# Ordering the first adj_lo slot 1 write after the last readers of h1_now in a two-pass GNN kernel written with explicit semaphores

A Trainium2 kernel in raw Bass, reviewed for correctness before it was run.

## The reference

~~~python
import numpy as np
import jax
import jax.numpy as jnp
def _softmax(x, axis=-1):
    return jax.nn.softmax(x, axis=axis)
def _gelu(x):
    return jax.nn.gelu(x, approximate=True)
def _silu(x):
    return jax.nn.silu(x)
def _sigmoid(x):
    return jax.nn.sigmoid(x)
def _layernorm(x, axis=-1, eps=1e-05):
    m = jnp.mean(x, axis=axis, keepdims=True)
    v = jnp.var(x, axis=axis, keepdims=True)
    return (x - m) / jnp.sqrt(v + eps)
def _scatter_add(tgt, idx, src, axis=0):
    return tgt.at[idx].add(src)
def _segment_sum(src, seg, n):
    return jax.ops.segment_sum(src, seg, n)
kernel_name = 'mk_adj_preln_d2_adj_r2_bf4812'
def setup_inputs(seed: int=0):
    np.random.seed(seed)
    _w = jnp.asarray
    def _rec_inputs():
        import jax
        import jax.numpy as jnp
        _gk = jax.random.key(seed)
        x = -0.0005207 + 1.001 * jax.random.normal(jax.random.fold_in(_gk, 1), (8192, 128), jnp.float32)
        _a = jax.random.bernoulli(jax.random.fold_in(_gk, 2), 0.00195312, (8192, 8192))
        _a = jnp.logical_or(_a, jnp.swapaxes(_a, -1, -2))
        _a = jnp.logical_or(_a, jnp.eye(8192, dtype=bool))
        _af = _a.astype(jnp.float32)
        _af = _af * jax.random.uniform(jax.random.fold_in(_gk, 3), (8192, 8192), jnp.float32, 0.05, 1)
        adj = _af
        return (x, adj)
    x, adj = _rec_inputs()
    def _L0_gnn_setup():
        import jax, jax.numpy as jnp
        import numpy as np
        ALPHA = 0.1
        N, F = (8192, 128)
        key = jax.random.key(seed)
        k1, k2, k3 = jax.random.split(key, 3)
        x = jax.random.normal(k1, (N, F), dtype=jnp.float32)
        adj = jax.random.uniform(k2, (N, N), dtype=jnp.float32)
        h = jax.random.normal(k3, (N, F), dtype=jnp.float32)
        return {'x': x, 'adj': adj, 'h': h}
    _L0_gnn_all = _L0_gnn_setup()
    _L0_gnn_in = {k: v for k, v in _L0_gnn_all.items() if k in ('h',)}
    del _L0_gnn_all
    def _L1_gnn_setup():
        import jax, jax.numpy as jnp
        import numpy as np
        N, DIM = (8192, 128)
        def _gru_cell(x, h, W_ih, W_hh, b_ih, b_hh):
            gi = x @ W_ih.T + b_ih
            gh = h @ W_hh.T + b_hh
            i_r, i_z, i_n = jnp.split(gi, 3, axis=-1)
            h_r, h_z, h_n = jnp.split(gh, 3, axis=-1)
            r = jax.nn.sigmoid(i_r + h_r)
            z = jax.nn.sigmoid(i_z + h_z)
            n = jnp.tanh(i_n + r * h_n)
            return (1.0 - z) * n + z * h
        key = jax.random.key(seed)
        ks = jax.random.split(key, 8)
        states = jax.random.normal(ks[0], (N, DIM), dtype=jnp.float32)
        adj = jax.random.uniform(ks[1], (N, N), dtype=jnp.float32)
        s = 1.0 / np.sqrt(DIM)
        W_msg = jax.random.uniform(ks[2], (DIM, DIM), minval=-s, maxval=s, dtype=jnp.float32)
        b_msg = jax.random.uniform(ks[3], (DIM,), minval=-s, maxval=s, dtype=jnp.float32)
        W_ih = jax.random.uniform(ks[4], (3 * DIM, DIM), minval=-s, maxval=s, dtype=jnp.float32)
        W_hh = jax.random.uniform(ks[5], (3 * DIM, DIM), minval=-s, maxval=s, dtype=jnp.float32)
        b_ih = jax.random.uniform(ks[6], (3 * DIM,), minval=-s, maxval=s, dtype=jnp.float32)
        b_hh = jax.random.uniform(ks[7], (3 * DIM,), minval=-s, maxval=s, dtype=jnp.float32)
        return {'states': states, 'adj': adj, 'W_msg': W_msg, 'b_msg': b_msg, 'W_ih': W_ih, 'W_hh': W_hh, 'b_ih': b_ih, 'b_hh': b_hh}
    _L1_gnn_all = _L1_gnn_setup()
    _L1_gnn_in = {k: v for k, v in _L1_gnn_all.items() if k in ('W_msg', 'b_msg', 'W_ih', 'W_hh', 'b_ih', 'b_hh')}
    del _L1_gnn_all
    return {'x': x, 'adj': adj, 'L0_gnn_h': _L0_gnn_in['h'], 'L1_gnn_W_msg': _L1_gnn_in['W_msg'], 'L1_gnn_b_msg': _L1_gnn_in['b_msg'], 'L1_gnn_W_ih': _L1_gnn_in['W_ih'], 'L1_gnn_W_hh': _L1_gnn_in['W_hh'], 'L1_gnn_b_ih': _L1_gnn_in['b_ih'], 'L1_gnn_b_hh': _L1_gnn_in['b_hh']}
def reference(x, adj, L0_gnn_h, L1_gnn_W_msg, L1_gnn_b_msg, L1_gnn_W_ih, L1_gnn_W_hh, L1_gnn_b_ih, L1_gnn_b_hh):
    import jax
    import jax.numpy as jnp
    def _L0_gnn_ref(x, adj, h):
        import jax, jax.numpy as jnp
        import numpy as np
        ALPHA = 0.1
        N, F = (8192, 128)
        return (1.0 - ALPHA) * (adj @ x) + ALPHA * h
    def _L1_gnn_ref(states, adj, W_msg, b_msg, W_ih, W_hh, b_ih, b_hh):
        import jax, jax.numpy as jnp
        import numpy as np
        N, DIM = (8192, 128)
        def _gru_cell(x, h, W_ih, W_hh, b_ih, b_hh):
            gi = x @ W_ih.T + b_ih
            gh = h @ W_hh.T + b_hh
            i_r, i_z, i_n = jnp.split(gi, 3, axis=-1)
            h_r, h_z, h_n = jnp.split(gh, 3, axis=-1)
            r = jax.nn.sigmoid(i_r + h_r)
            z = jax.nn.sigmoid(i_z + h_z)
            n = jnp.tanh(i_n + r * h_n)
            return (1.0 - z) * n + z * h
        agg = adj @ states
        msg = jax.nn.relu(agg @ W_msg.T + b_msg)
        return _gru_cell(msg, states, W_ih, W_hh, b_ih, b_hh)
    h = jnp.maximum(_layernorm(x, axis=-1), 0.0)
    x = x + _L0_gnn_ref(h, adj, L0_gnn_h)
    h = jnp.maximum(_layernorm(x, axis=-1), 0.0)
    x = x + _L1_gnn_ref(h, adj, L1_gnn_W_msg, L1_gnn_b_msg, L1_gnn_W_ih, L1_gnn_W_hh, L1_gnn_b_ih, L1_gnn_b_hh)
    return x
_drawn_inputs = setup_inputs
def setup_inputs(seed=0):
    import zlib
    import numpy as np
    out = dict(_drawn_inputs(seed))
    spreads = {}
    factors = {'L0_gnn_h': 3.516,
     'L1_gnn_b_msg': 55.502,
     'L1_gnn_W_hh': 3.674,
     'L1_gnn_b_ih': 22.98,
     'L1_gnn_b_hh': 30.311}
    for name, (base, spread) in spreads.items():
        noise = np.random.default_rng([zlib.crc32(name.encode()), seed]).standard_normal(out[name].shape)
        drawn = base * np.exp(spread * noise) if base else spread * noise
        out[name] = jnp.asarray(drawn.astype(out[name].dtype))
    for name, factor in factors.items():
        out[name] = (out[name] * factor).astype(out[name].dtype)
    return out
~~~

## The kernel before

This version failed with a data race:

~~~text
RaceCondition: Single-core race (core 0)
WRITE(adj_lo_56) without proper synchronization with prior op READ(h1_now_57) which is DVE instruction #223, but this WRITE is only synchronized with DVE instructions through #222.
Prior Instruction I-2784 : DVE TensorTensor wait:S[h_hi_ready]>=15 out=[dt.float32r@h1_lo_50_set+7168:[[8192, 128], [1, 512]]] in=[dt.float32@h1_now_57_set:[[1024, 128], [1, 512]], dt.float32@h1_hi_49_set+7168:[[8192, 128], [1, 512]]] op=AluOpType.subtract  update:S[h_ready]++1
Current Instruction I-2798 : DVE TensorTensor wait:S[hi_ready]>=4 out=[dt.float32r@adj_lo_56_set+3072:[[4096, 128], [1, 1024]]] in=[dt.float32@raw_54_set+3072:[[8192, 128], [1, 1024]], dt.float32@adj_hi_55_set+3072:[[4096, 128], [1, 1024]]] op=AluOpType.subtract  update:S[lo_ready]++1
~~~

~~~python
from contextlib import ExitStack
import concourse.bass as bass
from concourse import mybir
FP32 = mybir.dt.float32
FP32R = mybir.dt.float32r
ALU = mybir.AluOpType
ACT = mybir.ActivationFunctionType
P = 128
N = 8192
CH = 512
JT = 4
NC = N // CH
GW = JT * CH
RAW = 4
SPL = 2
XS = 8
HT = JT // 2
HALF = HT * CH
NH = 2 * SPL
HW = JT * P
NA = NC * NC
NB = NC * (NC + 1) // 2
ALPHA = 0.1
EPS = 1e-5
MSG, I_R, I_Z, I_N, H_R, H_Z, H_N = range(7)
def gnn_program(nc, adj, x_rows, x_cols, h_cols, weights, biases, identity, out):
    x2_spill = nc.dram_tensor("x2_spill", (NC, P, CH), FP32).ap()
    part_spill = nc.dram_tensor("part_spill", (NC, P, CH), FP32).ap()
    ctx = ExitStack()
    with ctx:
        at = [-(-nc.sbuf_base // 64) * 64]
        def place(name, shape, dtype=FP32, offset=None):
            size = 4
            for n in shape[1:]:
                size *= n
            if offset is None:
                offset, at[0] = at[0], at[0] + -(-size // 64) * 64
            return nc.alloc_sbuf_tensor_at(name, shape, dtype, offset=offset)
        h1_at = at[0]
        h1_hi = place("h1_hi", [P, NC, HW], FP32R)
        h1_lo = place("h1_lo", [P, NC, HW], FP32R)
        h2_hi = place("h2_hi", [P, NC, HW], FP32R)
        h2_lo_at = at[0]
        h2_lo = place("h2_lo", [P, NC, HW], FP32R)
        x_in = place("x_in", [P, NC, HW], offset=h2_lo_at)
        raw = place("raw", [P, RAW, GW])
        adj_hi = place("adj_hi", [P, SPL, GW], FP32R)
        adj_lo_at = at[0]
        adj_lo = place("adj_lo", [P, SPL, GW], FP32R)
        h1_now = place("h1_now", [P, 2, HW], offset=adj_lo_at + 4 * (SPL * GW - 2 * HW))
        ident = place("ident", [P, P])
        bias = place("bias", [P, 7])
        gate_bias = place("gate_bias", [P, 2])
        parts = place("parts", [P, 2, JT, 6])
        moments = place("moments", [P, 2, JT, 2])
        var_eps = place("var_eps", [P, 2, JT])
        rstd = place("rstd", [P, 2, JT])
        power = place("power", [P, JT])
        epsilon = place("epsilon", [P, JT])
        tenth = place("tenth", [P, 1])
        carrier = place("carrier", [P, 1])
        act_carrier = place("act_carrier", [P, 1])
        xc_in = place("xc_in", [P, CH])
        hc_in = place("hc_in", [P, CH])
        x_mix = place("x_mix", [P, CH])
        x2 = place("x2", [P, CH])
        normed = place("normed", [P, HW])
        part_out = place("part_out", [P, CH])
        assert at[0] <= nc.sbuf_usable_end
        at[0] = h1_at
        w_raw = place("w_raw", [P, 7, P])
        w_hi = place("w_hi", [P, 7, P], FP32R)
        w_lo = place("w_lo", [P, 7, P], FP32R)
        part_in = place("part_in", [P, CH])
        agg = place("agg", [P, CH])
        agg_hi = place("agg_hi", [P, CH], FP32R)
        agg_lo = place("agg_lo", [P, CH], FP32R)
        msg = place("msg", [P, CH])
        msg_hi = place("msg_hi", [P, CH], FP32R)
        msg_lo = place("msg_lo", [P, CH], FP32R)
        h2_sum = place("h2_sum", [P, HW])
        state = place("state", [P, CH])
        state_hi = place("state_hi", [P, CH], FP32R)
        state_lo = place("state_lo", [P, CH], FP32R)
        reset = place("reset", [P, CH])
        update = place("update", [P, CH])
        new = place("new", [P, CH])
        pre_a = place("pre_a", [P, CH])
        pre_b = place("pre_b", [P, CH])
        diff = place("diff", [P, CH])
        mixed = place("mixed", [P, CH])
        gru = place("gru", [P, CH])
        x2_in = place("x2_in", [P, CH])
        result = place("result", [P, CH])
        assert at[0] <= h1_at + 2 * 4 * NC * HW
        def bank(name, shape):
            return ctx.enter_context(nc.psum_tensor(name, shape, FP32))
        acc = bank("acc", [P, 2 * CH])
        acc2 = bank("acc2", [P, CH])
        turned = bank("turned", [P, CH])
        g_r = bank("g_r", [P, CH])
        g_z = bank("g_z", [P, CH])
        g_in = bank("g_in", [P, CH])
        g_hn = bank("g_hn", [P, CH])
        def sem(name):
            return ctx.enter_context(nc.semaphore(name))
        x_landed = [sem(f"x_landed{i}") for i in range(XS)]
        raw_landed = [sem(f"raw_landed{i}") for i in range(RAW)]
        const_landed = sem("const_landed")
        cols_landed = sem("cols_landed")
        cols_used = sem("cols_used")
        power_set = sem("power_set")
        hi_ready = sem("hi_ready")
        lo_ready = sem("lo_ready")
        adj_used = sem("adj_used")
        parts_ready = sem("parts_ready")
        moments_ready = sem("moments_ready")
        eps_added = sem("eps_added")
        rstd_ready = sem("rstd_ready")
        h1_now_ready = sem("h1_now_ready")
        normed_ready = sem("normed_ready")
        h_hi_ready = sem("h_hi_ready")
        h_ready = sem("h_ready")
        mix_half = sem("mix_half")
        mix_ready = sem("mix_ready")
        x2_ready = sem("x2_ready")
        x2_stored = sem("x2_stored")
        x2_turned = sem("x2_turned")
        part_ready = sem("part_ready")
        part_stored = sem("part_stored")
        w_landed = sem("w_landed")
        w_hi_ready = sem("w_hi_ready")
        w_ready = sem("w_ready")
        bias_ready = sem("bias_ready")
        part_landed = sem("part_landed")
        sum_ready = sem("sum_ready")
        state_turned = sem("state_turned")
        state_out = sem("state_out")
        state_hi_ready = sem("state_hi_ready")
        state_ready = sem("state_ready")
        agg_out = sem("agg_out")
        agg_hi_ready = sem("agg_hi_ready")
        agg_ready = sem("agg_ready")
        msg_done = sem("msg_done")
        msg_out = sem("msg_out")
        msg_hi_ready = sem("msg_hi_ready")
        msg_ready = sem("msg_ready")
        gates_done = sem("gates_done")
        reset_ready = sem("reset_ready")
        update_ready = sem("update_ready")
        pre_a_ready = sem("pre_a_ready")
        pre_ready = sem("pre_ready")
        new_ready = sem("new_ready")
        diff_ready = sem("diff_ready")
        mixed_ready = sem("mixed_ready")
        gru_ready = sem("gru_ready")
        x2_landed = sem("x2_landed")
        result_ready = sem("result_ready")
        out_stored = sem("out_stored")
        def row(t, k):
            return t[k] if isinstance(k, int) else t[bass.ds(k, 1)].rearrange("o p n -> (o p) n")
        def group(table, k):
            return table[:, k, :] if isinstance(k, int) else table[:, bass.ds(k, 1), :].rearrange("p o n -> p (o n)")
        def row_of(eng, turn):
            r = (turn // 2 + (turn % 2) * (NC - 1 - 2 * (turn // 2))) % NC
            return r if isinstance(turn, int) else eng.snap(r)
        def rows_of_pass_b(eng, name, split, first, second, third):
            last = eng.alloc_register(name + "_last")
            before = eng.alloc_register(name + "_before")
            first_at = eng.alloc_register(name + "_first_at")
            second_at = eng.alloc_register(name + "_second_at")
            third_at = eng.alloc_register(name + "_third_at")
            for register, value in ((last, 0), (before, 0), (first_at, NC), (second_at, NB), (third_at, NB)):
                eng.reg_mov(register, value)
            with eng.Fori(0, NB // RAW) as m4:
                for u in range(RAW):
                    m = RAW * m4 + u
                    split(m, u)
                    with eng.If(m == eng.snap(second_at)):
                        second(last, before)
                    with eng.If(m == eng.snap(third_at)):
                        third(last, before)
                        eng.reg_mov(before, eng.snap(last))
                        eng.reg_mov(last, eng.snap(last) + 1)
                    with eng.If(m == eng.snap(first_at)):
                        first(last, before, m)
                        blocks = eng.snap(NC - row_of(eng, eng.snap(last) + 1))
                        eng.reg_mov(second_at, m + 2 - (blocks < 2))
                        eng.reg_mov(third_at, m + 3 - (blocks < 2) - (blocks < 3))
                        eng.reg_mov(first_at, m + blocks)
        block = ctx.enter_context(nc.Block())
        @block.sync
        def _(sp):
            def load_x(q):
                sp.dma_start(x_in[:, q, :], x_rows[q]).then_inc(x_landed[q % XS], 16)
            def load_block(c, q):
                before = NC * c + q - RAW
                if isinstance(c, int):
                    if 0 <= before < NC:
                        sp.wait_ge(adj_used, 2 * (before + 1))
                    if before >= NC:
                        sp.wait_ge(lo_ready, 2 * (before - NC + 1))
                else:
                    sp.wait_ge(lo_ready, 2 * (before - NC + 1))
                sp.dma_start(raw[:, q % RAW, :], adj[NC * c + NC - 1 - q]).then_inc(raw_landed[q % RAW], 16)
            def load_cols(c):
                if not isinstance(c, int):
                    sp.wait_ge(mix_ready, c)
                sp.dma_start(xc_in[:, :], row(x_cols, c)).then_inc(cols_landed, 16)
                sp.dma_start(hc_in[:, :], row(h_cols, c)).then_inc(cols_landed, 16)
            def store_x2(k):
                sp.wait_ge(x2_ready, k + 1)
                sp.dma_start(row(x2_spill, k), x2[:, :]).then_inc(x2_stored, 16)
            def store_part(k):
                sp.wait_ge(part_ready, k)
                sp.dma_start(row(part_spill, k), part_out[:, :]).then_inc(part_stored, 16)
            for q in range(4):
                load_x(q)
            for q in range(NC):
                load_block(0, q)
                if q + 4 < NC:
                    load_x(q + 4)
            load_cols(0)
            sp.dma_start(ident[:, :], identity).then_inc(const_landed, 16)
            sp.dma_start(bias[:, :], biases).then_inc(const_landed, 16)
            def chunk(c):
                for q in range(NC):
                    load_block(c, q)
                    if q == 6:
                        store_x2(c - 1)
                        if not isinstance(c, int):
                            store_part(c - 1)
                    if q == 8:
                        load_cols(c)
            chunk(1)
            with sp.Fori(2, NC) as c:
                chunk(c)
            block_reg = sp.alloc_register("block_reg")
            left_reg = sp.alloc_register("left_reg")
            turn_reg = sp.alloc_register("turn_reg")
            sp.reg_mov(block_reg, 0)
            sp.reg_mov(left_reg, NC)
            sp.reg_mov(turn_reg, 0)
            def load_next(m, u):
                sp.wait_ge(lo_ready, 2 * (NA - NC + m - RAW + 1))
                sp.dma_start(raw[:, u, :], row(adj, sp.snap(block_reg))).then_inc(raw_landed[u], 16)
                sp.reg_mov(block_reg, sp.snap(block_reg) + 1)
                sp.reg_mov(left_reg, sp.snap(left_reg) - 1)
                with sp.If(sp.snap(left_reg) == 0):
                    turn = sp.snap(turn_reg) + 1
                    sp.reg_mov(turn_reg, turn)
                    r = row_of(sp, turn)
                    sp.reg_mov(block_reg, NC * r)
                    sp.reg_mov(left_reg, NC - r)
            for u in range(RAW):
                load_next(u, u)
            store_x2(NC - 1)
            store_part(NC - 1)
            sp.wait_ge(adj_used, 2 * NA)
            sp.dma_start(w_raw[:, :, :], weights).then_inc(w_landed, 16)
            with sp.Fori(1, NB // RAW) as m4:
                for u in range(RAW):
                    load_next(RAW * m4 + u, u)
        @block.gpsimd
        def _(pool):
            pool.memset(power[:, :], -0.5).then_inc(power_set, 1)
            pool.memset(epsilon[:, :], EPS).then_inc(power_set, 1)
            pool.memset(tenth[:, :], ALPHA).then_inc(power_set, 1)
            def inverse_deviation(n, b):
                pool.wait_ge(moments_ready, n + 1)
                pool.tensor_tensor(var_eps[:, b, :], moments[:, b, :, 1], epsilon[:, :], ALU.add).then_inc(eps_added, 1)
                pool.wait_ge(eps_added, n + 1)
                pool.tensor_tensor(rstd[:, b, :], var_eps[:, b, :], power[:, :], ALU.pow).then_inc(rstd_ready, 1)
            def mix(c):
                if not isinstance(c, int):
                    pool.wait_ge(x2_ready, c)
                pool.wait_ge(cols_landed, 32 * (c + 1))
                pool.tensor_tensor(x_mix[:, :], hc_in[:, :], tenth[:, 0:1].to_broadcast([P, CH]), ALU.mult)\
                    .then_inc(mix_half, 1)
                pool.wait_ge(mix_half, c + 1)
                pool.tensor_tensor(x_mix[:, :], x_mix[:, :], xc_in[:, :], ALU.add).then_inc(mix_ready, 1)
            pool.wait_ge(power_set, 3)
            for q in range(NC):
                inverse_deviation(q, q % 2)
            mix(0)
            with pool.Fori(1, NC) as c:
                inverse_deviation(NC + c - 1, 0)
                mix(c)
            inverse_deviation(2 * NC - 1, 0)
            pool.wait_ge(adj_used, 2 * NA)
            pool.memset(part_in[:, :], 0.0).then_inc(part_landed, 16)
            pool.memset(result[:, :], 0.0).then_inc(out_stored, 16)
            pool.wait_ge(h_ready, 2 * NC)
            def sum_state(k):
                r = row_of(pool, k)
                hi = group(h2_hi, r).bitcast(FP32)
                lo = group(h2_lo, r).bitcast(FP32)
                if not isinstance(k, int):
                    pool.wait_ge(state_turned, k)
                pool.tensor_tensor(h2_sum[:, :], hi, lo, ALU.add).then_inc(sum_ready, 1)
            def add_x2(k):
                pool.wait_ge(x2_landed, 16 * (k + 1))
                pool.wait_ge(out_stored, 16 * (k + 1))
                pool.wait_ge(gru_ready, k + 1)
                pool.tensor_tensor(result[:, :], gru[:, :], x2_in[:, :], ALU.add).then_inc(result_ready, 1)
            sum_state(0)
            sum_state(1)
            with pool.Fori(2, NC) as k:
                sum_state(k)
                add_x2(k - 2)
            add_x2(NC - 2)
            add_x2(NC - 1)
        @block.scalar
        def _(act):
            def hi_part(g, slot, turn):
                act.wait_ge(raw_landed[slot], 16 * turn)
                for h in range(2):
                    if not isinstance(g, int) or g >= NC + SPL:
                        act.wait_ge(adj_used, 2 * (g - SPL) + h + 1)
                    half = slice(h * HALF, (h + 1) * HALF)
                    act.activation(adj_hi[:, slot % SPL, half], raw[:, slot, half], ACT.Copy).then_inc(hi_ready, 1)
            def h1_hi_part(q):
                act.wait_ge(normed_ready, q + 1)
                if q >= 2:
                    act.wait_ge(adj_used, 2 * (q - 1))
                    act.wait_ge(h_ready, q - 1)
                act.activation(h1_now[:, q % 2, :], normed[:, :], ACT.Relu).then_inc(h1_now_ready, 1)
                act.wait_ge(h1_now_ready, q + 1)
                act.activation(h1_hi[:, q, :], h1_now[:, q % 2, :], ACT.Copy).then_inc(h_hi_ready, 1)
            def h_hi(n, table, k):
                act.wait_ge(normed_ready, n + 1)
                to = table[:, k, :] if isinstance(k, int) else \
                    table[:, bass.ds(k, 1), :].rearrange("p o n -> p (o n)")
                act.activation(to, normed[:, :], ACT.Relu).then_inc(h_hi_ready, 1)
            def part_evac(k):
                act.wait_ge(adj_used, 2 * NC * (k + 1))
                if not isinstance(k, int) or k > 1:
                    act.wait_ge(part_stored, 16 * (k - 1))
                act.activation(part_out[:, :], acc2[:, :], ACT.Copy).then_inc(part_ready, 1)
            for q in range(NC):
                h1_hi_part(q)
            def chunk(c):
                for q in range(NC):
                    hi_part(NC * c + q, q % RAW, (NC // RAW) * c + q // RAW + 1)
                    if q == 0:
                        if isinstance(c, int):
                            if c >= 2:
                                part_evac(c - 1)
                        else:
                            part_evac(c - 1)
                    if q == (1 if isinstance(c, int) else 3):
                        h_hi(NC + c - 1, h2_hi, c - 1)
            chunk(1)
            chunk(2)
            with act.Fori(3, NC) as c:
                chunk(c)
            part_evac(NC - 1)
            h_hi(2 * NC - 1, h2_hi, NC - 1)
            act.wait_ge(x2_stored, 16 * NC)
            act.wait_ge(part_stored, 16 * (NC - 1))
            act.wait_ge(w_landed, 16)
            act.activation(w_hi[:, :, :], w_raw[:, :, :], ACT.Copy).then_inc(w_hi_ready, 1)
            def load_part(k):
                r = row_of(act, k)
                act.dma_start(part_in[:, :], row(part_spill, r)).then_inc(part_landed, 16)
            def load_x2(k):
                r = row_of(act, k)
                act.dma_start(x2_in[:, :], row(x2_spill, r)).then_inc(x2_landed, 16)
            def store_result(k):
                r = row_of(act, k)
                act.wait_ge(result_ready, k + 1)
                act.dma_start(row(out, r), result[:, :]).then_inc(out_stored, 16)
            def agg_part(k):
                act.wait_ge(agg_out, k + 1)
                act.activation(agg_hi[:, :], agg[:, :], ACT.Copy).then_inc(agg_hi_ready, 1)
            def msg_part(k):
                act.wait_ge(msg_done, k + 1)
                act.activation(msg[:, :], acc2[:, :], ACT.Relu, bias=bias[:, MSG:MSG + 1]).then_inc(msg_out, 1)
                act.wait_ge(msg_out, k + 1)
                act.activation(msg_hi[:, :], msg[:, :], ACT.Copy).then_inc(msg_hi_ready, 1)
            def sigmoids(k):
                act.wait_ge(gates_done, k + 1)
                act.activation(reset[:, :], g_r[:, :], ACT.Sigmoid, bias=gate_bias[:, 0:1]).then_inc(reset_ready, 1)
                act.activation(update[:, :], g_z[:, :], ACT.Sigmoid, bias=gate_bias[:, 1:2]).then_inc(update_ready, 1)
            def new_state(k):
                act.wait_ge(pre_ready, k + 1)
                act.activation(new[:, :], pre_b[:, :], ACT.Tanh, bias=bias[:, I_N:I_N + 1]).then_inc(new_ready, 1)
                act.wait_ge(diff_ready, k + 1)
                act.activation(act_carrier[:, :], tenth[:, :], ACT.Copy)
            def state_part(k):
                act.wait_ge(state_turned, k + 1)
                act.activation(state[:, :], turned[:, :], ACT.Copy).then_inc(state_out, 1)
                act.activation(state_hi[:, :], turned[:, :], ACT.Copy).then_inc(state_hi_ready, 1)
            stored = act.alloc_register("act_stored")
            act.reg_mov(stored, 0)
            def first(last, before, m):
                with act.If(act.snap(last) >= 1):
                    msg_part(act.snap(before))
                agg_part(act.snap(last))
                load_part(act.snap(last) + 1)
            def second(last, before):
                with act.If(act.snap(last) >= 2):
                    store_result(act.snap(stored))
                    act.reg_mov(stored, act.snap(stored) + 1)
                with act.If(act.snap(last) >= 1):
                    load_x2(act.snap(before))
                    sigmoids(act.snap(before))
            def third(last, before):
                with act.If(act.snap(last) >= 1):
                    new_state(act.snap(before))
                state_part(act.snap(last))
            rows_of_pass_b(act, "act", lambda m, u: hi_part(NA + m, u, (NA + m - u) // RAW + 1), first, second, third)
            msg_part(NC - 2)
            agg_part(NC - 1)
            store_result(NC - 3)
            load_x2(NC - 2)
            sigmoids(NC - 2)
            new_state(NC - 2)
            state_part(NC - 1)
            msg_part(NC - 1)
            store_result(NC - 2)
            load_x2(NC - 1)
            sigmoids(NC - 1)
            new_state(NC - 1)
            store_result(NC - 1)
            act.wait_ge(out_stored, 16 * (NC + 1))
        @block.vector
        def _(dve):
            def lo_part(g, slot):
                for h in range(2):
                    if isinstance(g, int) and g == NC + SPL - 1 and h == 1:
                        dve.wait_ge(adj_used, 2 * NC)
                    dve.wait_ge(hi_ready, 2 * (g - NC) + h + 1)
                    half = slice(h * HALF, (h + 1) * HALF)
                    dve.tensor_tensor(adj_lo[:, slot % SPL, half], raw[:, slot, half],
                                      adj_hi[:, slot % SPL, half].bitcast(FP32), ALU.subtract).then_inc(lo_ready, 1)
            def statistics(n, rows, b):
                for t in range(JT):
                    last = dve.bn_stats(parts[:, b, t, :], rows[:, t * P:(t + 1) * P])
                last.then_inc(parts_ready, 1)
                dve.wait_ge(parts_ready, n + 1)
                dve.memset(carrier[:, :], 0.0)
                for t in range(JT):
                    last = dve.bn_aggr(moments[:, b, t, :], parts[:, b, t, :])
                last.then_inc(moments_ready, 1)
            def normalise(n, rows, b):
                if isinstance(n, int) and 0 < n < NC:
                    dve.wait_ge(h1_now_ready, n)
                elif not isinstance(n, int) or n:
                    dve.wait_ge(h_ready, n)
                dve.wait_ge(rstd_ready, n + 1)
                for t in range(JT):
                    last = dve.tensor_scalar(normed[:, t * P:(t + 1) * P], rows[:, t * P:(t + 1) * P],
                                             moments[:, b, t, 0:1], rstd[:, b, t:t + 1], ALU.subtract, ALU.mult)
                last.then_inc(normed_ready, 1)
            def h_lo(n, hi_table, lo_table, k):
                dve.wait_ge(h_hi_ready, n + 1)
                if isinstance(k, int):
                    hi, lo = hi_table[:, k, :], lo_table[:, k, :]
                else:
                    hi = hi_table[:, bass.ds(k, 1), :].rearrange("p o n -> p (o n)")
                    lo = lo_table[:, bass.ds(k, 1), :].rearrange("p o n -> p (o n)")
                dve.scalar_tensor_tensor(lo, normed[:, :], 0.0, hi.bitcast(FP32), ALU.max, ALU.subtract)\
                    .then_inc(h_ready, 1)
            def statistics_x(q):
                dve.wait_ge(x_landed[q % XS], 16 * (q // XS + 1))
                statistics(q, x_in[:, q, :], q % 2)
            def h1_lo_part(q):
                dve.wait_ge(h_hi_ready, q + 1)
                dve.tensor_tensor(h1_lo[:, q, :], h1_now[:, q % 2, :], h1_hi[:, q, :].bitcast(FP32), ALU.subtract)\
                    .then_inc(h_ready, 1)
            statistics_x(0)
            statistics_x(1)
            normalise(0, x_in[:, 0, :], 0)
            for q in range(NC):
                if q + 1 < NC:
                    normalise(q + 1, x_in[:, q + 1, :], (q + 1) % 2)
                if q + 2 < NC:
                    statistics_x(q + 2)
                h1_lo_part(q)
            def x2_evac(k):
                dve.wait_ge(adj_used, 2 * NC * (k + 1))
                dve.wait_ge(mix_ready, k + 1)
                if not isinstance(k, int) or k:
                    dve.wait_ge(x2_stored, 16 * k)
                src = acc[:, CH * (k % 2):CH * (k % 2) + CH] if isinstance(k, int) else \
                    acc[:, bass.ds(CH * (k % 2), CH)]
                dve.scalar_tensor_tensor(x2[:, :], src, 1.0 - ALPHA, x_mix[:, :], ALU.mult, ALU.add)\
                    .then_inc(x2_ready, 1)
            def x2_statistics(k):
                dve.wait_ge(x2_turned, k + 1)
                statistics(NC + k, turned[:, :], 0)
            def chunk(c):
                early = isinstance(c, int)
                for q in range(NC):
                    lo_part(NC * c + q, q % RAW)
                    if q == 0:
                        x2_evac(c - 1)
                    if q == 1:
                        x2_statistics(c - 1)
                    if q == (1 if early else 2):
                        normalise(NC + c - 1, turned[:, :], 0)
                    if q == (1 if early else 3):
                        h_lo(NC + c - 1, h2_hi, h2_lo, c - 1)
            chunk(1)
            chunk(2)
            with dve.Fori(3, NC) as c:
                chunk(c)
            x2_evac(NC - 1)
            x2_statistics(NC - 1)
            normalise(2 * NC - 1, turned[:, :], 0)
            h_lo(2 * NC - 1, h2_hi, h2_lo, NC - 1)
            dve.wait_ge(const_landed, 32)
            dve.tensor_tensor(gate_bias[:, :], bias[:, I_R:I_Z + 1], bias[:, H_R:H_Z + 1], ALU.add)\
                .then_inc(bias_ready, 1)
            dve.wait_ge(w_hi_ready, 1)
            dve.tensor_tensor(w_lo[:, :, :], w_raw[:, :, :], w_hi[:, :, :].bitcast(FP32), ALU.subtract)\
                .then_inc(w_ready, 1)
            def agg_evac(k, blocks_done):
                dve.wait_ge(adj_used, 2 * blocks_done)
                if isinstance(k, int):
                    src = acc[:, CH * (k % 2):CH * (k % 2) + CH]
                else:
                    src = acc[:, bass.ds(CH * (k % 2), CH)]
                dve.wait_ge(part_landed, 16 * (k + 1))
                dve.tensor_tensor(agg[:, :], src, part_in[:, :], ALU.add).then_inc(agg_out, 1)
                dve.wait_ge(agg_hi_ready, k + 1)
                dve.tensor_tensor(agg_lo[:, :], agg[:, :], agg_hi[:, :].bitcast(FP32), ALU.subtract)\
                    .then_inc(agg_ready, 1)
            def msg_split(k):
                dve.wait_ge(msg_hi_ready, k + 1)
                dve.tensor_tensor(msg_lo[:, :], msg[:, :], msg_hi[:, :].bitcast(FP32), ALU.subtract)\
                    .then_inc(msg_ready, 1)
            def new_input(k):
                dve.wait_ge(reset_ready, k + 1)
                dve.scalar_tensor_tensor(pre_a[:, :], g_hn[:, :], bias[:, H_N:H_N + 1], reset[:, :],
                                         ALU.add, ALU.mult).then_inc(pre_a_ready, 1)
                dve.wait_ge(pre_a_ready, k + 1)
                dve.tensor_tensor(pre_b[:, :], pre_a[:, :], g_in[:, :], ALU.add).then_inc(pre_ready, 1)
            def combine(k):
                dve.wait_ge(new_ready, k + 1)
                dve.tensor_tensor(diff[:, :], state[:, :], new[:, :], ALU.subtract).then_inc(diff_ready, 1)
                dve.wait_ge(diff_ready, k + 1)
                dve.wait_ge(update_ready, k + 1)
                dve.tensor_tensor(mixed[:, :], diff[:, :], update[:, :], ALU.mult).then_inc(mixed_ready, 1)
                dve.wait_ge(mixed_ready, k + 1)
                dve.tensor_tensor(gru[:, :], mixed[:, :], new[:, :], ALU.add).then_inc(gru_ready, 1)
            def state_split(k):
                dve.wait_ge(state_hi_ready, k + 1)
                dve.tensor_tensor(state_lo[:, :], state[:, :], state_hi[:, :].bitcast(FP32), ALU.subtract)\
                    .then_inc(state_ready, 1)
            def first(last, before, m):
                with dve.If(dve.snap(last) >= 1):
                    msg_split(dve.snap(before))
                agg_evac(dve.snap(last), NA + m)
            def second(last, before):
                with dve.If(dve.snap(last) >= 1):
                    new_input(dve.snap(before))
            def third(last, before):
                with dve.If(dve.snap(last) >= 1):
                    combine(dve.snap(before))
                state_split(dve.snap(last))
            rows_of_pass_b(dve, "dve", lambda m, u: lo_part(NA + m, u), first, second, third)
            msg_split(NC - 2)
            agg_evac(NC - 1, NA + NB)
            new_input(NC - 2)
            combine(NC - 2)
            state_split(NC - 1)
            msg_split(NC - 1)
            new_input(NC - 1)
            combine(NC - 1)
        @block.tensor
        def _(pe):
            def product(to, w_hi, w_lo, m_hi, m_lo, start):
                pe.matmul(to, w_hi, m_hi, start=start, stop=False, skip_group_check=True)
                pe.matmul(to, w_lo, m_hi, start=False, stop=False, skip_group_check=True)
                return pe.matmul(to, w_hi, m_lo, start=False, stop=False, skip_group_check=True)
            def aggregate(to, hi_table, lo_table, q, h, moving, start):
                for t in range(h * HT, (h + 1) * HT):
                    tile = slice(t * P, (t + 1) * P)
                    last = product(to, hi_table[:, q, tile], lo_table[:, q, tile], *moving(t), start and t == 0)
                return last
            def static_slot(slot):
                return lambda t: (adj_hi[:, slot, t * CH:(t + 1) * CH], adj_lo[:, slot, t * CH:(t + 1) * CH])
            def turn(src, ready, count, done):
                pe.wait_ge(ready, count)
                for t in range(JT):
                    last = pe.transpose(turned[:, t * P:(t + 1) * P], src[:, t * P:(t + 1) * P], ident[:, :])
                last.then_inc(done, 1)
            for q in range(NC):
                pe.wait_ge(h1_now_ready, q + 1)
                pe.wait_ge(raw_landed[q % RAW], 16 * (q // RAW + 1))
                for t in range(JT):
                    last = pe.matmul(acc[:, 0:CH], h1_now[:, q % 2, t * P:(t + 1) * P],
                                     raw[:, q % RAW, t * CH:(t + 1) * CH],
                                     start=q == 0 and t == 0, stop=False, skip_group_check=True)
                    if t % HT == HT - 1:
                        last.then_inc(adj_used, 1)
            pe.wait_ge(h_ready, NC)
            pe.wait_ge(const_landed, 32)
            with pe.Fori(1, NC) as c:
                bank1 = pe.snap(CH * (c % 2))
                def layer1(q, h):
                    return aggregate(acc[:, bass.ds(bank1, CH)], h1_hi, h1_lo, q, h, static_slot(q % SPL), q == 0)
                def layer2(q, h):
                    return aggregate(acc2[:, :], h2_hi, h2_lo, q, h, static_slot(q % SPL), q == 0)
                for h in range(2):
                    pe.wait_ge(lo_ready, 2 * NC * (c - 1) + h + 1)
                    layer1(0, h)
                turn(x2, x2_ready, c, x2_turned)
                with pe.If(c >= 2):
                    pe.wait_ge(part_ready, c - 1)
                pe.wait_ge(h_ready, NC + 1)
                for h in range(2):
                    layer2(0, h).then_inc(adj_used, 1)
                for q in range(1, NC):
                    for h in range(2):
                        pe.wait_ge(lo_ready, 2 * (NC * (c - 1) + q) + h + 1)
                        with pe.If(c > q):
                            if not h:
                                pe.wait_ge(h_ready, NC + q + 1)
                            layer2(q, h)
                        layer1(q, h).then_inc(adj_used, 1)
            turn(x2, x2_ready, NC, x2_turned)
            def gates(k):
                pe.wait_ge(state_ready, k + 1)
                for to, w in ((g_r, H_R), (g_z, H_Z), (g_hn, H_N)):
                    product(to[:, :], w_hi[:, w, :], w_lo[:, w, :], state_hi[:, :], state_lo[:, :], True)
                pe.wait_ge(msg_ready, k + 1)
                for to, w in ((g_r, I_R), (g_z, I_Z), (g_in, I_N)):
                    last = product(to[:, :], w_hi[:, w, :], w_lo[:, w, :], msg_hi[:, :], msg_lo[:, :], w == I_N)
                last.then_inc(gates_done, 1)
            def message(k):
                pe.wait_ge(agg_ready, k + 1)
                product(acc2[:, :], w_hi[:, MSG, :], w_lo[:, MSG, :], agg_hi[:, :], agg_lo[:, :], True)\
                    .then_inc(msg_done, 1)
            def turn_state(k):
                turn(h2_sum, sum_ready, k + 1, state_turned)
            pe.wait_ge(part_ready, NC - 1)
            done_reg = pe.alloc_register("pe_done")
            last_reg = pe.alloc_register("pe_last")
            before_reg = pe.alloc_register("pe_before")
            pe.reg_mov(done_reg, 0)
            pe.reg_mov(last_reg, 0)
            pe.reg_mov(before_reg, 0)
            with pe.Fori(0, NC) as turn_no:
                r = row_of(pe, turn_no)
                done = pe.snap(done_reg)
                acc_at = pe.snap(CH * (turn_no % 2))
                slots = [pe.snap(GW * ((done // 2 + i) % 2)) for i in range(2)]
                def block_of(q):
                    j = NC - 1 - q
                    pe.wait_ge(h_ready, NC + q + 1)
                    hi, lo = (a[:, :, :].rearrange("p s n -> p (s n)") for a in (adj_hi, adj_lo))
                    at = slots[j % 2]
                    for h in range(2):
                        pe.reg_mov(done_reg, pe.snap(done_reg) + 1)
                        pe.wait_ge(lo_ready, 2 * (NA - NC) + pe.snap(done_reg))
                        aggregate(acc[:, bass.ds(acc_at, CH)], h2_hi, h2_lo, q, h,
                                  lambda t: (hi[:, bass.ds(at + t * CH, CH)], lo[:, bass.ds(at + t * CH, CH)]), j == 0)\
                            .then_inc(adj_used, 1)
                block_of(NC - 1)
                with pe.If(turn_no >= 1):
                    with pe.If(turn_no >= 2):
                        gates(pe.snap(before_reg))
                    pe.wait_ge(w_ready, 1)
                    message(pe.snap(last_reg))
                    turn_state(pe.snap(last_reg))
                for q in range(NC - 2, -1, -1):
                    with pe.If(r <= q):
                        block_of(q)
                pe.reg_mov(before_reg, pe.snap(last_reg))
                pe.reg_mov(last_reg, turn_no)
            gates(NC - 2)
            message(NC - 1)
            turn_state(NC - 1)
            gates(NC - 1)
def kernel(x, adj, L0_gnn_h, L1_gnn_W_msg, L1_gnn_b_msg, L1_gnn_W_ih, L1_gnn_W_hh, L1_gnn_b_ih, L1_gnn_b_hh):
    import numpy as np
    import concourse.bacc as bacc
    from concourse.bass_utils import run_bass_kernel_spmd
    a = np.asarray
    blocks = a(adj).reshape(NC, CH, NC, JT, P).transpose(0, 2, 4, 3, 1)[:, ::-1].reshape(NA, P, GW)
    arrays = {
        "adj_in": blocks,
        "x_rows_in": a(x).reshape(NC, JT, P, P).transpose(0, 2, 1, 3).reshape(NC, P, HW),
        "x_cols_in": a(x).reshape(NC, CH, P).transpose(0, 2, 1),
        "h_cols_in": a(L0_gnn_h).reshape(NC, CH, P).transpose(0, 2, 1),
        "weights_in": np.concatenate([a(L1_gnn_W_msg), a(L1_gnn_W_ih), a(L1_gnn_W_hh)], 0).reshape(7, P, P).transpose(2, 0, 1),
        "biases_in": np.concatenate([a(L1_gnn_b_msg), a(L1_gnn_b_ih), a(L1_gnn_b_hh)], 0).reshape(7, P).transpose(1, 0),
        "identity_in": np.eye(P, dtype=np.float32),
    }
    arrays = {name: np.ascontiguousarray(v) for name, v in arrays.items()}
    nc = bacc.Bacc("TRN2", target_bir_lowering=False, num_devices=1)
    args = [nc.dram_tensor(name, v.shape, FP32, kind="ExternalInput").ap() for name, v in arrays.items()]
    out = nc.dram_tensor("out_cols", (NC, P, CH), FP32, kind="ExternalOutput").ap()
    gnn_program(nc, *args, out)
    r = run_bass_kernel_spmd(nc, [arrays], core_ids=[0])
    return np.ascontiguousarray(a(r.results[0]["out_cols"]).transpose(0, 2, 1).reshape(N, P))
~~~

## The change

The kernel runs two graph layers over an 8192×8192 adjacency. Chunk 0 uses plain fp32 matmuls on `raw` and `h1_now`. Later chunks split operands into fp32r high and low parts, start layer 2 early, and leave the remaining blocks and the GRU to a second pass. `h1_now` shares its bytes with the second half of slot 1 of `adj_lo` to save SBUF. The change makes the first DVE write into that half wait on `h_ready` as well as `adj_used`, so every split of layer 1's features has finished reading `h1_now`.

~~~diff
--- before.py
+++ after.py
@@ -429,8 +429,9 @@
             def lo_part(g, slot):
                 for h in range(2):
                     if isinstance(g, int) and g == NC + SPL - 1 and h == 1:
                         dve.wait_ge(adj_used, 2 * NC)
+                        dve.wait_ge(h_ready, NC)
                     dve.wait_ge(hi_ready, 2 * (g - NC) + h + 1)
                     half = slice(h * HALF, (h + 1) * HALF)
                     dve.tensor_tensor(adj_lo[:, slot % SPL, half], raw[:, slot, half],
                                       adj_hi[:, slot % SPL, half].bitcast(FP32), ALU.subtract).then_inc(lo_ready, 1)
~~~

## The check

The check is the build for the chip, then a run in the instruction-level simulator with its race detector on. The run must end, and the outputs must be finite and agree with the reference within bounds. The ways it can end:

A. it passes
B. a data race: two accesses to the same memory (SBUF, PSUM or DRAM) that nothing orders, a PSUM bank conflict among them
C. a semaphore race: a wait that different increments can meet, or an increment or clear that is not ordered with a wait and can change what the wait sees
D. deadlock or hang: instructions wait on each other for ever, whether the build finds the cycle, the simulator stops, or the run times out
E. NaN or inf turns up in an output or on the way
F. wrong values: finite, but they differ from the reference by more than the check allows
G. a read of memory that was never written or still holds another tile's data, or an access out of bounds
H. the build refuses the kernel: no space, an operand or instruction that the hardware rules do not allow, or a check of the builder such as low-precision accumulation
I. the chip stops the program with an error

## The review, before the run

**The changed place.** `h1_now` starts 4·(4096−1024) bytes into `adj_lo`, so it covers elements 3072–4095. That is exactly slot 1, half 1, first written by `lo_part` at g = 17, h = 1.
- `h1_lo_part` adds one to `h_ready` for each of 16 groups. `dve.wait_ge(h_ready, NC)` therefore covers the reads of both h1_now buffers, including the q = 14 read the detector named.
- ACT's copy out of `h1_now` is covered because each `h1_lo_part` waits on `h_hi_ready`. PE's reads are covered by `adj_used >= 32`.
- All 16 increments come earlier in the DVE stream, so the new wait cannot deadlock. The reported race is closed.

**First pass, safe.**
- `adj_used`: 32 after chunk 0, then two per block. `hi_part` waits for `2 * (g - SPL) + h + 1`, the matching half of block g−2. `lo_part` inherits this through `hi_ready`.
- `raw`: reload waits on `adj_used` for blocks below 16, then on `lo_ready`. `raw_landed` turns are 4c + q//4 + 1, which matches the loads.
- `acc` banks alternate. PE waits `x2_ready >= c` in chunk c, before chunk c+1 reuses that bank.
- `acc2`: PE waits `part_ready >= c-1`, which is `part_evac(c-1)`.
- `turned`, `parts`, `moments`, `rstd`: the next transpose follows `h_ready >= NC+c`, after the last `normalise`.
- `x_in` under `h2_lo`: `h_lo` waits on an ACT result that follows every read of `x_in`.
- Column loads: `load_cols(1)` has no `mix_ready` wait, but `store_x2(0)` before it waits on x2_ready, which implies `mix(0)`.
- Deadlock: in chunk 3 PE stops at q = 2 for `h_lo` at q = 3. `hi_part` for q = 3 needs only block q = 1, so it proceeds. Chunks 1 and 2 use the early positions.

**Between the passes, safe.** `w_raw`, `part_in` and `result` reuse the h1 tables only after `adj_used >= 512`. Pool's +16 on `part_landed` is ordered before the first `load_part` through `agg_out`. Row turns 0, 15, 1, 14… give 136 blocks, which is NB.

**Second pass, least trusted: `h2_sum` on Pool.** There is one `[P, HW]` buffer. Pool writes it in `sum_state`, and PE reads it in `turn_state(k)` after `sum_ready >= k+1`. The guard against overwriting is:

`if not isinstance(k, int): pool.wait_ge(state_turned, k)`

The calls are `sum_state(0)`, `sum_state(1)`, then `Fori(2, NC)`. Both peeled calls pass Python ints, so `sum_state(1)` skips the wait, although it needs `state_turned >= 1`.

After `h_ready >= 32`, Pool writes row 0's sum and at once writes row 15's sum into the same bytes. No semaphore wait lies between the two writes.

PE reaches `turn_state(0)` only at turn_no = 1, after sixteen blocks of row 0 and `message(0)`. Its wait `sum_ready >= 1` covers only the first Pool write. The second write is unordered with that read, and is also unordered with Pool's own first write.

The earlier report shows that the detector also checks pairs on one engine. It may name the Pool write pair, or the Pool write against the PE transpose. Without a detector, row chunk 0 would take the state of row chunk 15, giving finite wrong values.

No other semaphore supplies the order. Pool's last wait before these calls is `h_ready`, which says nothing about PE's transpose. From k = 2 on, the wait is present and correct.

**Build and numerics.** The earlier version built and reached the simulator; the change adds only one wait. The hi/lo products drop only the lo·lo term.

Chances: A 4%, B 88%, C 2%, D 2%, E 0.5%, F 2%, G 0.5%, H 0.5%, I 0.5%.
Forecast: B

## The result

The version failed with a data race.

~~~text
RaceCondition: Single-core race (core 0)
WRITE(h2_sum_86) without proper synchronization with prior op WRITE(h2_sum_86) which is Pool instruction #107, but this WRITE is only synchronized with Pool instructions through #104.
Prior Instruction I-965 :  PL TensorTensor wait:S[h_ready]>=32 out=[dt.float32@h2_sum_86_set:[[512, 128], [1, 512]]] in=[dt.float32@h2_hi_51_set:[[8192, 128], [1, 512]], dt.float32@h2_lo_52_set:[[8192, 128], [1, 512]]] op=AluOpType.add  update:S[sum_ready]++1
Current Instruction I-966 :  PL TensorTensor out=[dt.float32@h2_sum_86_set:[[512, 128], [1, 512]]] in=[dt.float32@h2_hi_51_set+7680:[[8192, 128], [1, 512]], dt.float32@h2_lo_52_set+7680:[[8192, 128], [1, 512]]] op=AluOpType.add  update:S[sum_ready]++1
~~~

## The repair

A later version passed the same check. Against the failing version:

~~~diff
--- before.py
+++ after.py
@@ -295,7 +295,7 @@
                 r = row_of(pool, k)
                 hi = group(h2_hi, r).bitcast(FP32)
                 lo = group(h2_lo, r).bitcast(FP32)
-                if not isinstance(k, int):
+                if not isinstance(k, int) or k:
                     pool.wait_ge(state_turned, k)
                 pool.tensor_tensor(h2_sum[:, :], hi, lo, ALU.add).then_inc(sum_ready, 1)
             def add_x2(k):
~~~

## Why

The fault is in Pool's second-pass code, which the change did not touch. `h2_sum` is a single `[P, HW]` buffer. `sum_state(k)` writes it on Pool, and `turn_state(k)` reads it on the tensor engine. The only guard before an overwrite is:

`if not isinstance(k, int):`
`pool.wait_ge(state_turned, k)`

The calls are `sum_state(0)`, `sum_state(1)`, then `with pool.Fori(2, NC) as k:`. The two peeled calls pass Python integers, so both skip the wait. That is harmless for k = 0: no earlier sum is in the buffer, and the h1 table that held its bytes before is covered by Pool's earlier `pool.wait_ge(adj_used, 2 * NA)`. For k = 1 the wait should have been `state_turned >= 1`.

The message fits this arithmetic. `row_of` gives row 0 for turn 0 and (0 + 1·15) % 16 = 15 for turn 1. With 512 elements per row, row 15 starts at 15·512 = 7680.

I-965 reads both tables with no offset, carries `wait:S[h_ready]>=32`, and is `sum_state(0)`. I-966 reads them at `+7680`, carries no wait, and is `sum_state(1)`. Both write the whole of `h2_sum`. Nothing made Pool wait for the first write to complete, so the detector reports write against write on one engine.

A second pair is open on the same bytes. The tensor engine reaches `turn_state(0)` only at `turn_no` 1, and there `turn(h2_sum, sum_ready, k + 1, state_turned)` waits for `sum_ready >= 1`. The first Pool write alone meets that wait. The second write is therefore unordered with the transposes that should read row 0's sum. The report names only the write pair.

The repair changes one condition: `if not isinstance(k, int) or k:`. Now k = 1 waits for `state_turned >= 1`. That increment is on the last transpose of `turn_state(0)`, which itself waited for `sum_ready >= 1`. The second write thus follows the read, and through it the first write. One wait closes both pairs, so this is a cure and not a way round the detector.

It adds no cycle. Everything that `turn_state(0)` needs from Pool, up to the first sum, comes before the new wait, and `add_x2(0)` comes later in Pool's code. The passing run confirms that the kernel ends.

A wait on `sum_ready >= 1` before the second write would order the two writes but leave the transpose of row 0 exposed (not run).

The line of the change under review, `dve.wait_ge(h_ready, NC)`, has nothing to do with this report. It orders the first `adj_lo` write into the bytes of `h1_now` after the last DVE reads there. The earlier report on those buffers did not return, and the line remains in the version that passed. The `sum_state` lines were the same in the kernel before, whose run stopped at the earlier race.

The report's #107 is the prior write, I-965. The evidence does not show how the detector numbers Pool's instructions, so #104 is not tied to a call here. Nor does it show what values the failing version would have given.

## On a chip

The fault would very likely do harm on a chip: `wait_ge(state_turned, k)` is missing for k = 1, so Pool can put row 15's sum into `h2_sum` long before the tensor engine has worked through row 0's blocks and transposes the buffer, giving row chunk 0 a finite but wrong state. The two Pool writes alone would probably land in order, since the Trainium skill's "GPSIMD Engine Reference" says each core works through its own 16 partitions and starts the next instruction when its share is done. This rests on the code and that page; no chip run is shown.

## The review in hindsight

The review was right in letter and place. The deciding step was to take the guard `if not isinstance(k, int): pool.wait_ge(state_turned, k)` and run it for each peeled call instead of only for the loop: "Both peeled calls pass Python ints, so `sum_state(1)` skips the wait, although it needs `state_turned >= 1`."

It also used the earlier DVE-against-DVE report to conclude that pairs on one engine are checked. On that ground it offered the Pool write pair as one of two possible reports, and that is the one that came.

One detail is incomplete. It places `turn_state(0)` after "sixteen blocks of row 0 and `message(0)`", but `block_of(NC - 1)` of row 15 also runs first at `turn_no` 1. That makes seventeen blocks and only widens the window.

## What to carry to other kernels

When the first trips of a loop are peeled and a guard tests `isinstance(k, int)`, evaluate the guard for every peeled value: with one buffer, every trip after the very first must be ordered after the previous reader, and the first must still be ordered after whatever used the same bytes before. Prefer to wait on the reader's semaphore: where the reader itself waited for the earlier write, that orders both the earlier read and, through it, that write. Issue order on one engine did not count as ordering for the race detector here. After one race is fixed, go through the later phases again, because the first report had hidden this one.
